# A change to a kernel

A Trainium2 kernel in Tile for eight cores. Each change is traced through the code before it is run; then its result is given, and at the end why.

## The reference

~~~python
import numpy as np
import jax
import jax.numpy as jnp
def _softmax(x, axis=-1):
    return jax.nn.softmax(x, axis=axis)
def _gelu(x):
    return jax.nn.gelu(x, approximate=True)
def _silu(x):
    return jax.nn.silu(x)
def _sigmoid(x):
    return jax.nn.sigmoid(x)
def _layernorm(x, axis=-1, eps=1e-05):
    m = jnp.mean(x, axis=axis, keepdims=True)
    v = jnp.var(x, axis=axis, keepdims=True)
    return (x - m) / jnp.sqrt(v + eps)
def _scatter_add(tgt, idx, src, axis=0):
    return tgt.at[idx].add(src)
def _segment_sum(src, seg, n):
    return jax.ops.segment_sum(src, seg, n)
kernel_name = 'mk_vit_tower_cls_d1_tok_img256_r4_b2dc70'
def setup_float32(seed: int=0):
    np.random.seed(seed)
    _w = jnp.asarray
    def _rec_inputs():
        import jax
        import jax.numpy as jnp
        _rk = jax.random.key(0)
        x = -0.00016672 + 0.999947 * jax.random.normal(jax.random.fold_in(_rk, 1), (128, 3, 224, 224), jnp.float32)
        cls_tok = 0.02 * jax.random.normal(jax.random.fold_in(_rk, 5), (1, 1, 64), jnp.float32)
        return (x, cls_tok)
    x, cls_tok = _rec_inputs()
    def _L0_tok_setup():
        import jax, jax.numpy as jnp
        import numpy as np
        PATCH = 16
        key = jax.random.key(0)
        k1, k2, k3 = jax.random.split(key, 3)
        B, C, H, Wd = (64, 3, 96, 96)
        E = 64
        pdim = PATCH * PATCH * C
        x = jax.random.normal(k1, (B, C, H, Wd), dtype=jnp.float32)
        W = jax.random.normal(k2, (E, pdim), dtype=jnp.float32) * pdim ** (-0.5)
        b = jax.random.normal(k3, (E,), dtype=jnp.float32) * 0.01
        return {'x': x, 'W': W, 'b': b}
    _L0_tok_all = _L0_tok_setup()
    _L0_tok_in = {k: v for k, v in _L0_tok_all.items() if k in ('W', 'b')}
    del _L0_tok_all
    def _L0_attn_setup():
        import jax, jax.numpy as jnp
        import numpy as np
        key = jax.random.key(0)
        k1, k2, k3 = jax.random.split(key, 3)
        d = 64
        x = jax.random.normal(k1, (8, 512, d), dtype=jnp.float32)
        Wq = jax.random.normal(k2, (d, d), dtype=jnp.float32) * d ** (-0.5)
        Wk = jax.random.normal(k3, (d, d), dtype=jnp.float32) * d ** (-0.5)
        return {'x': x, 'Wq': Wq, 'Wk': Wk}
    _L0_attn_all = _L0_attn_setup()
    _L0_attn_in = {k: v for k, v in _L0_attn_all.items() if k in ('Wq', 'Wk')}
    del _L0_attn_all
    def _L0_ffn_setup():
        import jax, jax.numpy as jnp
        import numpy as np
        E = 8
        K = 2
        D = 64
        H = 128
        DOUT = 64
        EPS = 1e-05
        key = jax.random.key(0)
        ks = jax.random.split(key, 9)
        s = 0.02
        return {'x': jax.random.normal(ks[0], (4, 2048, D), jnp.float32), 'gamma': 1.0 + 0.05 * jax.random.normal(ks[1], (D,), jnp.float32), 'beta': 0.05 * jax.random.normal(ks[2], (D,), jnp.float32), 'Wr': 0.01 * jax.random.normal(ks[3], (D, E), jnp.float32), 'br': jnp.zeros((E,), jnp.float32), 'W1': s * jax.random.normal(ks[4], (E, D, H), jnp.float32), 'b1': s * jax.random.normal(ks[5], (E, H), jnp.float32), 'W2': s * jax.random.normal(ks[6], (E, H, DOUT), jnp.float32), 'b2': s * jax.random.normal(ks[7], (E, DOUT), jnp.float32)}
    _L0_ffn_all = _L0_ffn_setup()
    _L0_ffn_in = {k: v for k, v in _L0_ffn_all.items() if k in ('gamma', 'beta', 'Wr', 'br', 'W1', 'b1', 'W2', 'b2')}
    del _L0_ffn_all
    return {'x': x, 'cls_tok': cls_tok, 'L0_tok_W': _L0_tok_in['W'], 'L0_tok_b': _L0_tok_in['b'], 'L0_attn_Wq': _L0_attn_in['Wq'], 'L0_attn_Wk': _L0_attn_in['Wk'], 'L0_ffn_gamma': _L0_ffn_in['gamma'], 'L0_ffn_beta': _L0_ffn_in['beta'], 'L0_ffn_Wr': _L0_ffn_in['Wr'], 'L0_ffn_br': _L0_ffn_in['br'], 'L0_ffn_W1': _L0_ffn_in['W1'], 'L0_ffn_b1': _L0_ffn_in['b1'], 'L0_ffn_W2': _L0_ffn_in['W2'], 'L0_ffn_b2': _L0_ffn_in['b2']}
def reference_float32(x, cls_tok, L0_tok_W, L0_tok_b, L0_attn_Wq, L0_attn_Wk, L0_ffn_gamma, L0_ffn_beta, L0_ffn_Wr, L0_ffn_br, L0_ffn_W1, L0_ffn_b1, L0_ffn_W2, L0_ffn_b2):
    import jax
    import jax.numpy as jnp
    def _L0_tok_ref(x, W, b):
        import jax, jax.numpy as jnp
        import numpy as np
        PATCH = 16
        B, C, H, Wd = x.shape
        p = PATCH
        nH, nW = (H // p, Wd // p)
        patches = x.reshape(B, C, nH, p, nW, p)
        patches = patches.transpose(0, 2, 4, 1, 3, 5)
        patches = patches.reshape(B, nH * nW, C * p * p)
        return jnp.einsum('bnk,ek->bne', patches, W) + b
    def _L0_attn_ref(x, Wq, Wk):
        import jax, jax.numpy as jnp
        import numpy as np
        d = x.shape[-1]
        scale = d ** (-0.5)
        q = jnp.einsum('bnd,ed->bne', x, Wq)
        k = jnp.einsum('bnd,ed->bne', x, Wk)
        sim = jnp.einsum('bid,bjd->bij', q, k) * scale
        attn = jax.nn.softmax(sim, axis=-1)
        out = jnp.einsum('bij,bjd->bid', attn, x)
        return out
    def _L0_ffn_ref(x, gamma, beta, Wr, br, W1, b1, W2, b2):
        import jax, jax.numpy as jnp
        import numpy as np
        E = 8
        K = 2
        D = 64
        H = 128
        DOUT = 64
        EPS = 1e-05
        mu = jnp.mean(x, axis=-1, keepdims=True)
        var = jnp.mean(jnp.square(x - mu), axis=-1, keepdims=True)
        xn = (x - mu) * jax.lax.rsqrt(var + EPS) * gamma + beta
        logits = jnp.einsum('bsd,de->bse', xn, Wr) + br
        top_vals, top_idx = jax.lax.top_k(logits, K)
        w = jax.nn.softmax(top_vals, axis=-1)
        w_full = jnp.einsum('bsk,bske->bse', w, jax.nn.one_hot(top_idx, E, dtype=w.dtype))
        y = jnp.zeros(x.shape[:-1] + (DOUT,), x.dtype)
        for e in range(E):
            h = jax.nn.gelu(jnp.einsum('bsd,dh->bsh', xn, W1[e]) + b1[e], approximate=False)
            y_e = jnp.einsum('bsh,hd->bsd', h, W2[e]) + b2[e]
            y = y + y_e * w_full[..., e, None]
        return y
    h = _L0_tok_ref(x, L0_tok_W, L0_tok_b)
    h = jnp.concatenate([jnp.broadcast_to(cls_tok, (h.shape[0], 1, h.shape[2])), h], axis=1)
    h = h + _L0_attn_ref(_layernorm(h, axis=-1), L0_attn_Wq, L0_attn_Wk)
    h = h + _L0_ffn_ref(_layernorm(h, axis=-1), L0_ffn_gamma, L0_ffn_beta, L0_ffn_Wr, L0_ffn_br, L0_ffn_W1, L0_ffn_b1, L0_ffn_W2, L0_ffn_b2)
    return h
_drawn_inputs = setup_float32
def setup_float32(seed=0):
    import zlib
    import numpy as np
    out = dict(_drawn_inputs(seed))
    spreads = {'L0_ffn_br': (0.0, 0.365)}
    factors = {'cls_tok': 3.915,
     'L0_tok_b': 3.084,
     'L0_ffn_gamma': 8.0,
     'L0_ffn_beta': 8.0,
     'L0_ffn_Wr': 6.459,
     'L0_ffn_W1': 4.409,
     'L0_ffn_b1': 8.0,
     'L0_ffn_W2': 4.367,
     'L0_ffn_b2': 11.761}
    for name, (base, spread) in spreads.items():
        noise = np.random.default_rng([zlib.crc32(name.encode()), seed]).standard_normal(out[name].shape)
        drawn = base * np.exp(spread * noise) if base else spread * noise
        out[name] = jnp.asarray(drawn.astype(out[name].dtype))
    for name, factor in factors.items():
        out[name] = (out[name] * factor).astype(out[name].dtype)
    return out
def setup_inputs():
    return {k: jnp.asarray(v).astype(jnp.bfloat16) for k, v in setup_float32(0).items()}
def reference(**inputs):
    out = reference_float32(**{k: v.astype(jnp.float32) for k, v in inputs.items()})
    return jax.tree.map(lambda v: v.astype(jnp.bfloat16), out)
~~~

## The kernel

This version passes the check below. Parts that the changes do not touch are left out, as marked.

~~~python
import random
import numpy as np
import ml_dtypes
import concourse.bass as bass
import concourse.tile as tile
from concourse import mybir
from concourse.libnrt import logical_to_physical_core_id, PhysicalAddress
from concourse.replica_groups import get_dma_mask_from_physical
BF = mybir.dt.bfloat16
F32 = mybir.dt.float32
F32R = mybir.dt.float32r
ACT = mybir.ActivationFunctionType
OP = mybir.AluOpType
# ... lines 14 to 18 left out
N = 197
T = 8 * N
# ... lines 21 to 23 left out
class Op:
    def __init__(self, eng, dur, fn, deps=(), alloc=None, free=None, pri=0, rel=0.0):
        self.eng, self.dur, self.fn, self.deps = eng, dur, fn, [d for d in deps if d is not None]
        self.alloc, self.free = alloc or {}, free or {}
        self.pri, self.rel = pri, rel
        self.t0 = self.end = None
def list_schedule(ops, banks, start, seed):
# ... lines 31 to 33 left out
    for op in ops:
        op.t0 = op.end = None
        op.p2 = op.pri + amp * rng.gauss(0, 1)
        op.ids = {}
        op.nd = len(op.deps)
    succ = {}
    for op in ops:
        for d in op.deps:
            succ.setdefault(id(d), []).append(op)
    eng = {}
    idle = {k: [(start, i) for i in range(n)] for k, n in banks.items()}
    held = {}
    ready = [(i, op) for i, op in enumerate(ops) if op.nd == 0]
    idx = {id(op): i for i, op in enumerate(ops)}
    rdy = {id(op): op.rel for op in ops}
    left = len(ops)
    while left:
        best = None
        for i, op in ready:
            t = max(rdy[id(op)], eng.get(op.eng, start))
            ok = True
            for k, n in op.alloc.items():
# ... lines 56 to 66 left out
        _, t, i, op = best
        op.t0, op.end = t, t + op.dur
        eng[op.eng] = op.end
        for k, n in op.alloc.items():
            idle[k].sort()
            op.ids[k] = [b_[1] for b_ in idle[k][:n]]
            del idle[k][:n]
        for k, bs in op.free.items():
            for src, j in bs:
# ... lines 76 to 82 stand in the diff
                ready.append((idx[id(o2)], o2))
        left -= 1
    return max(o.end for o in ops)
def _consts():
    c = np.zeros((128, 780), np.float32)
    eye = np.eye(128, dtype=np.float32)
    c[:, 0:128] = eye
    blk = np.zeros((128, 128), np.float32)
    blk[0:64, 0:64] = 1.0 / 64
# ... lines 92 to 103 left out
def kernel(tc, ins, outs):
    nc = tc.nc
    with nc.allow_low_precision("bf16 intermediates"):
        _kernel(tc, ins, outs)
def _kernel(tc, ins, outs):
    nc = tc.nc
    x = ins["x"]
    out = outs[0]
    PE, V, S, G, SP = nc.tensor, nc.vector, nc.scalar, nc.gpsimd, nc.sync
# ... lines 113 to 115 left out
    with st:
        cp = st.enter_context(tc.sbuf_pool(name="cp", bufs=1))
        sa = ExitStack()
        xp = sa.enter_context(tc.sbuf_pool(name="xp", bufs=2))
        wk = sa.enter_context(tc.sbuf_pool(name="wk", bufs=4))
        pm = sa.enter_context(tc.psum_pool(name="pm", bufs=1))
# ... lines 122 to 127 left out
        def bank(dt=F32, n=512, pk="m"):
            op = cur[0]
            if op is None:
                i = cur[1] % 8
                cur[1] += 1
            else:
                i = op.ids[pk][op.k.get(pk, 0)]
                op.k[pk] = op.k.get(pk, 0) + 1
            return pools[pk].tile([128, n], dt, name=f"{pk}{i}")
        def keep_warm(k, t_):
            for _ in range(k):
                PE.matmul(t_[:, 0:256], Wm[:, 0:128], Wm[:, 0:256], start=True, stop=True)
        ET = mybir.EngineType
        sa.enter_context(tc.manual_schedule(engines={ET.PE, ET.Activation, ET.DVE, ET.Pool, ET.SP}))
        S.preload_act_table_set("natural_log_exp_and_others")
        Wn = cp.tile([64, 4, 1024], BF, name="Wn")
        C = cp.tile([128, 780], BF, name="C")
        SP.dma_start(Wn[:, 0, 0:768], ins["L0_tok_W"][:, :])
        S.dma_start(C[:], ctab[:, :])
        I = C[:, 0:128]
        Cblk = C[:, 128:256]
        Oblk = C[:, 256:384]
        Isel = [C[:, 384:448], C[:, 448:512]]
        gam = cp.tile([128, 1], BF, name="gam")
        bet = cp.tile([64, 1], BF, name="bet")
        Wqk = cp.tile([64, 2, 64], BF, name="Wqk")
        W1r = cp.tile([128, 8, 128], BF, name="W1r")
        W2 = cp.tile([128, 8, 64], BF, name="W2")
        Wrr = cp.tile([128, 8], BF, name="Wrr")
        b1r = cp.tile([8, 128], BF, name="b1r")
        b2r = cp.tile([8, 64], BF, name="b2r")
        brr = cp.tile([1, 8], BF, name="brr")
        brow = cp.tile([1, 2, 2, 64], BF, name="brow")
        xo = [[xp.tile([128, 14, 2, 14, 16], BF, name=f"x{col}") for col in range(2)] for o in range(2)]
        def zero(t_, eng):
            dst = t_[:].rearrange("p a b c d -> p a (b c d)")
            if eng is V:
                V.tensor_copy(dst, Z0[:].unsqueeze(1).to_broadcast([128, 14, 448]))
            else:
                S.activation(dst.bitcast(F32), Z0[:].bitcast(F32).unsqueeze(1).to_broadcast([128, 14, 224]), ACT.Copy)
        def load(o):
            n = 0
            for rp in range(2):
                for col in range(2):
                    for r in (2 * rp, 2 * rp + 1):
                        img = 4 * o + r + 8 * col
                        for c in range(3):
                            eng = G if n % 4 == 3 else SP
                            n += 1
                            eng.dma_start(
# ... lines 178 to 184 left out
        S.activation(Wn[:, :, 768:1024].bitcast(F32), Z0[0:64, 0:256].bitcast(F32).unsqueeze(1).to_broadcast([64, 4, 128]),
                     ACT.Copy)
        brow = cp.tile([1, 2, 2, 64], BF, name="brow")
        G.dma_start(brow[:, 0], ins["L0_tok_b"][:].unsqueeze(0).unsqueeze(0).to_broadcast([1, 2, 64]))
        G.dma_start(brow[:, 1], ins["cls_tok"][0].unsqueeze(0).to_broadcast([1, 2, 64]))
        G.dma_start(Wqk[:, 0, :], ins["L0_attn_Wq"][:, :])
        G.dma_start(Wqk[:, 1, :], ins["L0_attn_Wk"][:, :])
        load(0)
        wtile = bank()
# ... lines 194 to 197 left out
        WT = cp.tile([128, 32, 64], BF, name="WT")
        Wv = Wn[:].rearrange("e r (cp q) -> e q (r cp)", q=32)
        for k in range(4):
            wtp = bank()
            for i in range(8):
                PE.matmul(wtp[:, 64 * i:64 * i + 64], Wv[:, 8 * k + i, :], C[0:64, 0:64], start=True, stop=True)
            dst = WT[:, 8 * k:8 * k + 8, :].rearrange("p a b -> p (a b)")
            if k % 2:
                S.copy(dst, wtp[:])
            else:
                V.tensor_copy(dst, wtp[:])
        keep_warm(9, wtile)
        bps = bank()
        for i in range(2):
            PE.matmul(bps[:, i:i + 1], brow[:, i].rearrange("o r e -> o (r e)"), C[0:1, 580:581], start=True, stop=True,
                      skip_group_check=True)
# ... lines 214 to 217 left out
        atp = bank()
        for h in range(2):
            sl = slice(64 * h, 64 * h + 64)
            PE.matmul(atp[sl, 0:64], Wqk[:, 1, :], Wqk[:, 0, :], start=True, stop=True)
            V.tensor_scalar(AT[sl, sl], atp[sl, 0:64], 0.125, None, OP.mult)
        acp = bank()
        PE.matmul(acp[:, 0:128], Cblk, AT[:], start=True, stop=True)
        ACR = cp.tile([128, 128], F32R, name="ACR")
        V.tensor_copy(ACR[:], acp[:, 0:128])
        zero(xo[1][0], S)
        zero(xo[1][1], S)
        load(1)
        for h in range(2):
            sl = slice(64 * h, 64 * h + 64)
            SP.dma_start(gam[sl, :], ins["L0_ffn_gamma"][:].unsqueeze(1))
            SP.dma_start(W1r[sl, :, :], ins["L0_ffn_W1"].rearrange("e d h -> d e h"))
            G.dma_start(Wrr[sl, :], ins["L0_ffn_Wr"][:, :])
        SP.dma_start(bet[:], ins["L0_ffn_beta"][:].unsqueeze(1))
        SP.dma_start(W2[:], ins["L0_ffn_W2"].rearrange("e h d -> h e d"))
        G.dma_start(b1r[:], ins["L0_ffn_b1"][:, :])
        G.dma_start(b2r[:], ins["L0_ffn_b2"][:, :])
        G.dma_start(brr[:], ins["L0_ffn_br"][:].unsqueeze(0))
        eps1 = cp.tile([128, 1], F32, name="eps1")
        eps2 = cp.tile([128, 1], F32, name="eps2")
        V.memset(eps1[:], EPS)
# ... lines 243 to 250 stand in the diff
        for q in range(4):
            hT = cp.tile([128, 2, N], F32R, name=f"hT{q}")
            V.tensor_copy(hT[:, :, 0:1], cls[:].unsqueeze(1).to_broadcast([128, 2, 1]))
            hTs.append(hT)
        xhT = cp.tile([128, T], BF, name="xhT")
        h2T = cp.tile([128, T], BF, name="h2T")
        ops = []
        def add(eng, dur, fn, deps=(), alloc=0, free=0, pri=0, rel=0.0):
            if not isinstance(alloc, dict):
                alloc = {"m": alloc} if alloc else {}
            if not isinstance(free, dict):
                free = {"m": [free] if isinstance(free, tuple) else list(free)} if free else {}
            op = Op(eng, dur, fn, deps, alloc, free, pri, rel)
            ops.append(op)
            return op
        SL = 4
        def patch(qs, rel, pri):
            st_ = {}
            last = first = None
            for t0 in range(0, 32, SL):
                def f(t0=t0):
                    if t0 == 0:
                        for q in qs:
                            for g in range(2):
                                st_[q, g] = bank()
                        if len(qs) == 1:
                            st_["w"] = bank()
                    for t in range(t0, t0 + SL):
                        if len(qs) == 1 and t % 2 == 0:
                            for k in range(2):
                                r = 2 * (1 - qs[0] % 2) + k
                                PE.matmul(
                                    st_["w"][64 * k:64 * k + 64, 0:392], Wm[32 * r:32 * r + 32, 0:64],
                                    Z0[32 * r:32 * r + 32, 0:392], start=True, stop=True,
                                    tile_position=(32 * r, 64 * k), skip_group_check=True,
                                )
                        for col in range(2):
                            for q in qs:
                                o, rp = divmod(q, 2)
                                for g in range(2):
                                    r = 2 * rp + g
                                    PE.matmul(
# ... lines 293 to 298 left out
                last = add("P", 0.163 * SL + 0.1, f, [last], alloc=(3 if len(qs) == 1 else 4) if t0 == 0 else 0,
                           free=(first, 2) if len(qs) == 1 and t0 == 28 else 0, pri=pri, rel=rel)
                first = first or last
            return last, st_, {(q, g): (first, 2 * i + g) for i, q in enumerate(qs) for g in range(2)}
        def unit(q, gs, pt_, pri):
# ... lines 304 to 311 left out
            def A(*a, **k):
                return add(*a, pri=pri, **k)
            ev = []
            for i, g in enumerate(gs):
                if i == 0:
                    ev.append(A("A", 0.31, lambda g=g: S.activation(
                        hT[:, g, 1:N], epb[q, g][:, 0:196], ACT.Identity, bias=biasf[:]), [dep], free=epf[q, g]))
                else:
                    ev.append(A("D", 0.33, lambda g=g: V.tensor_scalar(
                        hT[:, g, 1:N], epb[q, g][:, 0:196], biasf[:], None, OP.add), [dep], free=epf[q, g]))
            def layernorm(tag, srcs, deps, eps, scale, dst):
# ... lines 323 to 331 left out
                oS = A("A", 0.05 + 0.33 * f, fS, [oC], free=(oC, 0))
# ... lines 333 to 347 left out
                return A("D", 0.06 + 0.42 * f, lambda: V.tensor_tensor(
                    dst(), D[tag + "c"][:, 0:W], D[tag + "r"][:, 0:W], OP.mult), [oE, oC2], free=(oC2, 0))
# ... lines 350 to 373 left out
            for g in range(ng):
                def fS(g=g):
                    sps = [bank() for h in range(2)]
                    D["s", g] = sps
                    for b in range(2):
                        for h in range(2):
                            sl = slice(64 * h, 64 * h + 64)
                            PE.matmul(sps[h][0:99, b * N:(b + 1) * N], D["xnT"][sl, g, 98 * b:98 * b + 99],
                                      D["gT"][sl, g, :], start=True, stop=True)
                oS = A("P", 0.45, fS, [ogT] + ([oR[0][0]] if g else []), alloc=2)
# ... lines 384 to 393 left out
            for g in range(ng):
                def fST(g=g):
                    stp = [bank() for h in range(2)]
                    D["t", g] = stp
                    for b in range(2):
                        for h in range(2):
                            sl = slice(64 * h, 64 * h + 64)
# ... lines 401 to 403 left out
                for h in range(2):
# ... lines 405 to 412 left out
                    oN = A("P", 0.4, fN, [oST0, oR[g][h]])
                    def fX(g=g, h=h):
                        pt = wk.tile([128, 2, N], BF, name="pt", bufs=16)
                        S.activation(pt[0:99].rearrange("p b n -> p (b n)"), D["t", g][h][0:99, 0:394], ACT.Exp)
                        D["p", g, h] = pt
                    oEx.append(A("A", 0.38, fX, [oN], free=(oST0, h)))
            def fDA(g):
                if g == 0:
                    D["dn"] = bank()
                    D["av"] = bank()
                for dst, lhs in ((D["dn"], None), (D["av"], D["xn"])):
                    for b, k in ((0, 98), (1, 99)):
                        for h in range(2):
                            sl = slice(64 * h, 64 * h + 64)
                            PE.matmul(dst[sl, g * N:(g + 1) * N],
                                      C[0:k, 580:644] if lhs is None else lhs[0:k, g, b, sl], D["p", g, h][0:k, b, :],
                                      start=(b == 0), stop=(b == 1), skip_group_check=True)
            oDA = []
            for g in range(ng):
                oDA.append(A("P", 0.8, lambda g=g: fDA(g), oEx + [oxn] + oDA, alloc=2 if g == 0 else 0))
# ... lines 433 to 435 left out
            oLd = A("A", 0.05 + 0.33 * f, fLd, oDA, free=(oDA[0], 0))
# ... lines 437 to 440 left out
            def fU():
                D["u"] = wk.tile([128, 394], F32R, name="u")
                V.tensor_tensor(D["u"][:, 0:W], D["av"][:, 0:W], D["rd"][:, 0:W], OP.mult)
            oU = A("D", 0.06 + 0.42 * f, fU, [oRd], free=(oDA[0], 1))
            lo = 394 * q + N * g0
            cs = slice(lo, lo + W)
            oX2 = layernorm("b", lambda: [hTf, D["u"][:, 0:W]], [oU], eps2, 1.0 + EPS, lambda: xhrT[:, cs])
            A("G", 0.4 + 0.4 * f, lambda: G.tensor_copy(xhT[:, cs], xhrT[:, cs].bitcast(F32)), [oX2])
            A("G", 0.4 + 0.8 * f, lambda: G.tensor_tensor(
                h2T[:, cs], D["u"][:, 0:W].bitcast(F32), hTf.bitcast(F32), OP.add), [oU])
# ... lines 451 to 453 left out
        brb = cp.tile([128, 8], F32, name="brb")
        Bm = cp.tile([64, 8, 64], BF, name="Bm")
        def f_w1g():
            gamf = cp.tile([128, 1], F32, name="gamf")
            V.tensor_copy(gamf[:], gam[:])
            V.tensor_scalar(W1g[:], W1r[:], gamf[:], None, OP.mult)
            for h in range(2):
                sl = slice(64 * h, 64 * h + 64)
                V.tensor_scalar(WrP[sl, 8 * h:8 * h + 8], Wrr[sl, :], gamf[sl, :], None, OP.mult)
        fps = {}
        def f_fold_pe():
            fp = fps[0] = bank()
            for e in range(8):
                PE.matmul(fp[:, e:e + 1], W1r[0:64, e, :], bet[:], start=(e == 0), stop=False, skip_group_check=True)
            PE.matmul(fp[:, 0:8], b1r[:], C[0:8, 0:8], start=False, stop=True, skip_group_check=True)
            fp2 = fps[1] = fp[:, 16:24]
            PE.matmul(fp2[:, 0:8], bet[:].to_broadcast([64, 128]), Wrr[0:64, :], start=True, stop=False)
            PE.matmul(fp2[:, 0:8], C[0:1, 580:708], brr[:], start=False, stop=True)
            fp3 = fps[2] = fp[:, 64:128]
            PE.matmul(fp3[0:64, 0:64], C[0:8, 516:580], b2r[:], start=True, stop=True)
        def f_fold_dve():
            V.tensor_copy(b1p[:], fps[0][:, 0:8])
            V.tensor_copy(brb[:], fps[1][:, 0:8])
            b2rep = cp.tile([64, 64], BF, name="b2rep")
            V.tensor_copy(b2rep[:], fps[2][0:64, 0:64])
            V.tensor_tensor(
                Bm[:], C[0:64, 708:716].unsqueeze(2).to_broadcast([64, 8, 64]),
                b2rep[:].unsqueeze(1).to_broadcast([64, 8, 64]), OP.mult,
# ... lines 482 to 488 stand in the diff
            def tl(nm, shp=(8,)):
                return cp.tile([128, 9] + list(shp), F32, name=nm, bufs=1)[:, 0:nI]
            def bc(a_):
# ... lines 492 to 504 stand in the diff
                return seq[-1]
            L = tl(f"L{g}")
            m1, m2, dd, th, w2 = (tl(f"{n_}{g}", ()) for n_ in ("m1", "m2", "dd", "th", "w2"))
            e1, e2, L2, df = (tl(f"{n_}{g}") for n_ in ("e1", "e2", "L2", "df"))
            w = cp.tile([128, 9, 8], F32, name=f"wful{g}")
# ... lines 510 to 525 stand in the diff
            d(0.26, lambda: V.tensor_reduce(m2, L2, AX.X, OP.max))
            o2 = d(0.15, lambda: V.tensor_tensor(dd, m2, m1, OP.subtract))
            if use_tanh:
                o3 = add("A", 0.15, lambda: S.activation(th, dd, ACT.Tanh, scale=0.5), [o2], pri=-5)
            else:
                o3 = add("A", 0.15, lambda: S.activation(th, dd, ACT.Exp), [o2], pri=pri)
            d(0.2, lambda: V.tensor_tensor(e2, L2, bc(m2), OP.is_equal))
            d(0.2, lambda: V.tensor_tensor(df, e2, e1, OP.subtract))
            if use_tanh:
                d(0.2, lambda: V.tensor_scalar(w2, th, 0.5, 0.5, OP.mult, OP.add), deps=[o3])
            else:
                d(0.2, lambda: V.tensor_scalar(w2, th, 1.0, None, OP.add), deps=[o3])
                d(0.2, lambda: V.reciprocal(w2, w2))
                d(0.2, lambda: V.tensor_tensor(w2, w2, th, OP.mult))
            d(0.25, lambda: V.tensor_tensor(df, df, bc(w2), OP.mult))
            o4 = d(0.25, lambda: V.tensor_tensor(w[:, 0:nI], e1, df, OP.add))
            d(0.2, lambda: V.tensor_copy(wb[:, 0:8 * nI], w[:, 0:nI].rearrange("p i e -> p (i e)")))
            def f_t():
                tp = D["tp"] = bank(BF, 1024, pk)
                PE.transpose(tp[0:64, 0:128], wb[:, 0:64], I)
                if g == 2:
                    PE.transpose(tp[0:8, 128:256], wb[:, 64:72], I)
            o5 = add("P", 0.3, f_t, [seq[-1]], alloc={pk: 1}, pri=pri)
            def f_c():
                wT = cp.tile([64, 128], BF, name=f"wT{g}")
                V.tensor_copy(wT[:], D["tp"][0:64, 0:128])
                wTs[g] = wT
                if g == 2:
                    wT3 = cp.tile([8, 128], BF, name="wT3")
                    V.tensor_copy(wT3[:], D["tp"][0:8, 128:256])
                    wTs[3] = wT3
            o6 = add("D", 0.2, f_c, [o5], free={pk: [(o5, 0)]}, pri=pri)
            return o4, o6
        def emit(ops, pk, sends=()):
            order = sorted(ops, key=lambda o_: o_.t0)
            busy = {}
            for op in ops:
                for k, bs in op.free.items():
                    for src, j in bs:
                        busy.setdefault((k, src.ids[k][j]), []).append((src.t0, op.end))
            pend = None
            sends = sorted(sends, key=lambda x_: x_[0].end)
            for op in order:
                while sends and sends[0][0].end <= op.t0:
                    sends.pop(0)[1]()
                if op.eng == "P":
                    if pend is not None and op.t0 - pend > 0.25:
                        for i in reversed(range(NBANK[pk])):
                            if all(b_ < pend - 0.3 or a_ > op.t0 + 0.3 for a_, b_ in busy.get((pk, i), [])):
                                keep_warm(round((op.t0 - pend) * 0.65 / 0.13), pools[pk].tile([128, 512], F32, name=f"{pk}{i}"))
# ... lines 576 to 599 left out
        oW = add("D", 0.8, f_w1g, rel=24.0, pri=9)
        oF = add("P", 1.2, f_fold_pe, rel=24.0, pri=9, alloc=1)
        oB = add("D", 1.0, f_fold_dve, [oF], free=(oF, 0), pri=9)
        router(0, "m", [q0, q1, oW, oB], 9, False)
        router(1, "m", [q1, q2, oW, oB], 9, False)
        for op in ops:
            if op.eng == "P":
                op.dur *= PW
        search(ops, {"m": 8}, 7.0, SEED_A, "A")
        emit(ops, "m")
        sa.close()
        sb = st.enter_context(tc.sbuf_pool(name="sb", bufs=1, reuse_waits="tile"))
# ... lines 612 to 625 stand in the diff
                def f_u(e=e, Z=Z):
                    z = Z[0] = bank(F32, 1024, "z").rearrange("p (h n) -> p h n", h=2)
# ... lines 628 to 634 stand in the diff
        accs = {}
        def down(g, wdep, tdep, pri):
            def f_s():
                acc = accs[g] = bank(pk="a").rearrange("p (h f) -> p h f", h=2)
                PE.matmul(acc.rearrange("p h f -> p (h f)"), wTs[g][:], Bm[:].rearrange("p s d -> p (s d)"),
                          start=True, stop=False, skip_group_check=True)
                for h in range(2):
                    for s in range(4):
                        PE.matmul(acc[:, h, 64 * s:64 * s + 64], h2T[:, 512 * g + s:512 * g + 512:4], Isel[h],
                                  start=False, stop=False, skip_group_check=True)
            last = oS = add("P", 1.2, f_s, [tdep], alloc={"a": 1}, pri=pri)
            ids = [oS]
            for ep in range(4):
                for h in range(2):
                    X = {}
                    def f_y(ep=ep, h=h, X=X):
                        Y = X[0] = bank(pk="y").rearrange("p (e s d) -> p e s d", e=2, s=4)
                        for ei in range(2):
# ... lines 653 to 695 stand in the diff
                for arm in tc.SwitchCoreId([mybir.EngineType.Pool, mybir.EngineType.SP], n=256):
                    lg = arm.logical
                    r = lg % 8
                    base = lg - r
                    ph = [logical_to_physical_core_id(base + k, arm.node_id_4) for k in range(8)]
                    if r != 0:
                        mask = get_dma_mask_from_physical(int(arm) % 128, ph[0])
                        pa_ = PhysicalAddress.from_phys(ph[0], node_id=arm.node_id_4)
                        cc.remote_dma(recv[g][:, r], outsb[g][:], remote_sem=cc.sems[g],
                                      pid=pa_.pnc, routing_id=pa_.rid, dma_engine_mask=mask)
                    else:
# ... lines 707 to 732 stand in the diff
            search(ops, {"z": 2, "y": 3, "a": 1}, 0.0, SEED_B, "B")
            with tc.manual_schedule(engines={ET.PE, ET.Activation, ET.DVE, ET.Pool, ET.SP}):
                emit(ops, "y", [(ends[g], lambda g=g: send(g)) for g in range(4)])
~~~

## The check

Each version is built for the chip and then run in the instruction-level simulator with its race detector on. The run must end, and the outputs must be finite and agree with the reference within bounds. A version can fail by a data race, a semaphore race, a deadlock, NaN or inf, wrong values, a read of memory that it has not written, or a refusal by the build. The simulator fills memory that was never written with NaN and refuses most reads of bytes that still belong to an earlier tile. Tile gives a tile its slot at its first write; tiles of one tag take their slots in the order in which the code first writes them, while other ready work may be reordered; a deadlock over slots is found when the kernel is built.

## Change 1, to the kernel above

~~~diff
--- before.py
+++ after.py
@@ -76,7 +76,7 @@
                 idle[k].append((op.end, src.ids[k][j]))
         ready.remove((i, op))
         for o2 in succ.get(id(op), ()):
-            lat = (0.22 if op.eng == "P" else 0.12) if o2.eng != op.eng else 0.0
+            lat = (0.22 if op.eng == "P" else 0.12) if o2.eng != op.eng else 0.0 if op.eng == "P" else 0.13
             rdy[id(o2)] = max(rdy[id(o2)], op.end + lat)
             o2.nd -= 1
             if o2.nd == 0:
@@ -243,8 +243,8 @@
         V.memset(eps2[:], EPS * EPS)
         WrP = cp.tile([128, 128], F32R, name="WrP")
         V.memset(WrP[:].bitcast(F32), 0.0)
-        xhrT = cp.tile([128, T + 64], F32R, name="xhrT")
-        V.memset(xhrT[:, T:T + 64].bitcast(F32), 0.0)
+        xhrT = cp.tile([128, T + 256], F32R, name="xhrT")
+        V.memset(xhrT[:, T:T + 256].bitcast(F32), 0.0)
         CblkR = cp.tile([128, 128], F32R, name="CblkR")
         V.tensor_copy(CblkR[:], Cblk)
         hTs = []
@@ -482,7 +482,8 @@
             )
         ws = {}
         wTs = {}
-        LO = T - 64
+        A0, B0 = 1024, 1320
+        LO = B0 - 64
         def router(g, pk, deps, pri, use_tanh, rel=0.0):
             nI = 9 if g == 2 else 8
             D = {}
@@ -492,13 +493,17 @@
                 return a_.unsqueeze(2).to_broadcast([128, nI, 8])
             def f_pe():
                 lp = D["lp"] = bank(pk=pk)
-                lpv = lp[:, 0:96].rearrange("p (s e) -> p s e", e=16)
-                for s_ in range(4):
-                    PE.matmul(lpv[:, s_, :], xhrT[:, 512 * g + s_:512 * g + 512:4], WrP[:, 0:16], start=True, stop=True)
-                if g == 2:
-                    for h, c0 in ((0, LO), (1, LO - 64)):
-                        PE.matmul(lpv[:, 4 + h, :], xhrT[:, c0:c0 + 128], WrP[:, 0:16], start=True, stop=True)
-            o1 = add("P", 0.6, f_pe, deps, alloc={pk: 1}, pri=pri, rel=rel)
+                lpv = lp[:, 0:288].rearrange("p (s e) -> p s e", e=16)
+                if g < 2:
+                    for s_ in range(4):
+                        PE.matmul(lpv[:, s_, :], xhrT[:, 512 * g + s_:512 * g + 512:4], WrP[:, 0:16], start=True, stop=True)
+                else:
+                    items = [(A0 + s_, 4) for s_ in range(4)] + [(B0 + s_, 4) for s_ in range(4)] + [(LO, 1)]
+                    for i, (c0, k) in enumerate(items):
+                        for h in range(2):
+                            c1 = c0 - 64 * k * h
+                            PE.matmul(lpv[:, 2 * i + h, :], xhrT[:, c1:c1 + 127 * k + 1:k], WrP[:, 0:16], start=True, stop=True)
+            o1 = add("P", 1.4 if g == 2 else 0.6, f_pe, deps, alloc={pk: 1}, pri=pri, rel=rel)
             seq = [o1]
             def d(dur, fn, free=0, deps=()):
                 seq.append(add("D", dur, fn, [seq[-1]] + list(deps), free={pk: [(o1, 0)]} if free else 0, pri=pri))
@@ -510,16 +515,18 @@
             wb = cp.tile([128, 72], BF, name=f"wb{g}")
             ws[g] = w
             def f_l():
-                lpv = D["lp"][:, 0:96].rearrange("p (s e) -> p s e", e=16)
-                V.tensor_tensor(
-                    L[:, 0:8].rearrange("p (h s) e -> p h s e", h=2),
-                    lpv[:, 0:4, :].rearrange("p s (h e) -> p h s e", h=2),
-                    brb[:].unsqueeze(1).unsqueeze(1).to_broadcast([128, 2, 4, 8]), OP.add)
-                if g == 2:
+                lpv = D["lp"][:, 0:288].rearrange("p (s e) -> p s e", e=16)
+                if g < 2:
+                    V.tensor_tensor(
+                        L[:, 0:8].rearrange("p (h s) e -> p h s e", h=2),
+                        lpv[:, 0:4, :].rearrange("p s (h e) -> p h s e", h=2),
+                        brb[:].unsqueeze(1).unsqueeze(1).to_broadcast([128, 2, 4, 8]), OP.add)
+                else:
                     for h in range(2):
                         sl = slice(64 * h, 64 * h + 64)
-                        V.tensor_tensor(L[sl, 8], lpv[sl, 4 + h, 8 * h:8 * h + 8], brb[sl, :], OP.add)
-            d(0.16, f_l, free=1)
+                        V.tensor_tensor(L[sl], lpv[sl, h:18:2, 8 * h:8 * h + 8],
+                                        brb[sl, :].unsqueeze(1).to_broadcast([64, 9, 8]), OP.add)
+            d(0.28 if g == 2 else 0.16, f_l, free=1)
             d(0.26, lambda: V.tensor_reduce(m1, L, AX.X, OP.max))
             d(0.26, lambda: V.tensor_tensor(e1, L, bc(m1), OP.is_equal))
             d(0.26, lambda: V.scalar_tensor_tensor(L2, e1, -1e30, L, OP.mult, OP.add))
@@ -612,14 +619,13 @@
         for k, nm in (("z", "pz"), ("y", "py"), ("a", "pa")):
             pools[k] = st.enter_context(tc.psum_pool(name=nm, bufs=1, reuse_waits="tile"))
         hm = sb.tile([128, 8, 2, T], BF, name="hm")
-        outsb = [cp.tile([128, 2, 256], BF, name=f"os{g}") for g in range(3)]
-        outsb.append(cp.tile([128, 64], BF, name="os3"))
-        recv = [cp.tile([128, 8, 2, 256], BF, name=f"rv{g}") for g in range(3)]
-        recv.append(cp.tile([128, 8, 64], BF, name="rv3"))
+        WO = (512, 512, 320, 256)
+        outsb = [cp.tile([128, w_], BF, name=f"os{g}") for g, w_ in enumerate(WO)]
+        recv = [cp.tile([128, 8, w_], BF, name=f"rv{g}") for g, w_ in enumerate(WO)]
         ops.clear()
         GL = {}
         def up(g):
-            lo, hi = (512 * g, 512 * g + 512) if g < 3 else (1536, T)
+            lo, hi = ((0, 512), (512, A0), (A0, B0), (B0, T))[g]
             n = hi - lo
             for e in range(8):
                 Z = {}
@@ -628,7 +634,7 @@
                     for h in range(2):
                         sl = slice(64 * h, 64 * h + 64)
                         PE.matmul(z[:, h, 0:n], W1g[sl, e, :], xhT[sl, lo:hi], start=True, stop=True)
-                oU = add("P", n * 0.00083 + 0.1, f_u, alloc={"z": 1}, pri=0)
+                oU = add("P", n * 0.00083 + 0.17, f_u, alloc={"z": 1}, pri=0)
                 def f_g(e=e, Z=Z):
                     S.activation(hm[:, e, :, lo:hi], Z[0][:, :, 0:n], ACT.Gelu, bias=b1p[:, e:e + 1])
                 GL[g, e] = add("A", 0.145 + 2 * n * 0.000833, f_g, [oU], free={"z": [(oU, 0)]}, pri=1)
@@ -653,43 +659,90 @@
                             for s in range(4):
                                 PE.matmul(Y[:, ei, s, :], hm[:, 2 * ep + ei, h, 512 * g + s:512 * g + 512:4],
                                           W2[:, 2 * ep + ei, :], start=True, stop=True, skip_group_check=True)
-                    oY = add("P", 0.55, f_y, [GL[g, 2 * ep], GL[g, 2 * ep + 1]], alloc={"y": 1}, pri=pri)
+                    oY = add("P", 0.48, f_y, [GL[g, 2 * ep], GL[g, 2 * ep + 1]], alloc={"y": 1}, pri=pri)
                     def f_w(ep=ep, h=h, X=X):
-                        wy = X[1] = sb.tile([128, 2, 4, 64], BF, name="wy", bufs=4)
+                        wy = X[1] = sb.tile([128, 2, 4, 64], BF, name="wy", bufs=8)
                         wv = ws[g][:, 4 * h:4 * h + 4, 2 * ep:2 * ep + 2].rearrange("p s e -> p e s")
                         V.tensor_tensor(wy[:], X[0], wv.unsqueeze(3).to_broadcast([128, 2, 4, 64]), OP.mult)
                     oW = add("D", 0.61, f_w, [oY, wdep], free={"y": [(oY, 0)]}, pri=pri)
                     def f_p(X=X):
-                        V.tensor_tensor(X[1][:, 0], X[1][:, 0], X[1][:, 1], OP.add)
-                    oP = add("D", 0.2, f_p, [oW], pri=pri)
+                        G.tensor_tensor(X[1][:, 0], X[1][:, 0], X[1][:, 1], OP.add)
+                    oP = add("G", 0.6, f_p, [oW], pri=pri)
                     def f_i(ep=ep, h=h, X=X):
                         PE.matmul(accs[g][:, h, :], I, X[1][:, 0].rearrange("p s d -> p (s d)"),
                                   start=False, stop=(ep == 3), skip_group_check=True)
                     ids.append(add("P", 0.22, f_i, [oP, oS], pri=pri))
-            return add("D", 0.6, lambda: V.tensor_copy(outsb[g][:], accs[g]), ids, free={"a": [(oS, 0)]}, pri=pri)
-        def down3(wdep, tdep, pri):
-            X = {}
-            def f_y():
-                acc = X["a"] = bank(pk="a").rearrange("p (h f) -> p h f", h=2)
-                Y = X["y"] = bank(pk="y").rearrange("p (e d) -> p e d", e=8)
-                PE.matmul(acc[:, 0, 0:64], wTs[3][:], b2r[:], start=True, stop=False, skip_group_check=True)
-                for h in range(2):
-                    sl = slice(64 * h, 64 * h + 64)
-                    PE.matmul(acc[sl, 0, 0:64], h2T[:, LO:T], Isel[h], start=False, stop=False, skip_group_check=True)
+            return add("D", 0.6, lambda: V.tensor_copy(outsb[g][:], accs[g].rearrange("p h f -> p (h f)")), ids, free={"a": [(oS, 0)]}, pri=pri)
+        def down_packed(g, base, i0, left, wdep, tdep, pri):
+            ks = slice(8 * i0, 8 * i0 + 32)
+            def f_s():
+                acc = accs[g] = bank(pk="a")
+                PE.matmul(acc[:, 0:256], wTs[2][ks, :], Bm[ks, i0:i0 + 4].rearrange("p s d -> p (s d)"),
+                          start=True, stop=False, skip_group_check=True)
+                if left:
+                    PE.matmul(acc[:, 256:320], wTs[3][:], b2r[:], start=True, stop=False, skip_group_check=True)
+                for s in range(4):
+                    for h in range(2):
+                        PE.matmul(acc[64 * h:64 * h + 64, 64 * s:64 * s + 64], h2T[:, base + s:base + 256:4], Isel[h],
+                                  start=False, stop=False, skip_group_check=True)
+                if left:
+                    for h in range(2):
+                        PE.matmul(acc[64 * h:64 * h + 64, 256:320], h2T[:, LO:LO + 64], Isel[h], start=False, stop=False,
+                                  skip_group_check=True)
+            oS = add("P", 1.2, f_s, [tdep], alloc={"a": 1}, pri=pri)
+            ids = [oS]
+            gu = 2 if left else 3
+            def piece(gels, f_y, wview, f_i, dur):
+                X = {}
+                def f_y_():
+                    X[0] = bank(pk="y")
+                    f_y(X[0])
+                oY = add("P", dur, f_y_, gels, alloc={"y": 1}, pri=pri)
+                def f_w():
+                    X[1] = sb.tile([128, 512], BF, name="wy", bufs=8)
+                    wv, n0 = wview()
+                    k = n0 // 64
+                    V.tensor_tensor(X[1][:].rearrange("p (e s d) -> p e s d", s=k, d=64),
+                                    X[0].rearrange("p (e s d) -> p e s d", s=k, d=64),
+                                    wv.unsqueeze(3).to_broadcast([128, 8 // k, k, 64]), OP.mult)
+                oW = add("D", 0.61, f_w, [oY, wdep], free={"y": [(oY, 0)]}, pri=pri)
+                oP = oW
+                if left:
+                    oP = add("G", 0.6, lambda: G.tensor_tensor(X[1][:, 0:256], X[1][:, 0:256], X[1][:, 256:512], OP.add),
+                             [oW], pri=pri)
+                ids.append(add("P", 0.22 if left else 0.44, lambda: f_i(X[1]), [oP, oS], pri=pri))
+            for ep in range(4):
+                def f_y(Y, ep=ep):
+                    Y = Y.rearrange("p (e s d) -> p e s d", e=2, s=4)
+                    for ei in range(2):
+                        for s in range(4):
+                            for h in range(2):
+                                PE.matmul(Y[64 * h:64 * h + 64, ei, s, :], hm[:, 2 * ep + ei, h, base + s:base + 256:4],
+                                          W2[:, 2 * ep + ei, :], start=True, stop=True, skip_group_check=True)
+                def f_i(wy, ep=ep):
+                    for ei in range(1 if left else 2):
+                        PE.matmul(accs[g][:, 0:256], I, wy[:, 256 * ei:256 * ei + 256],
+                                  start=False, stop=(ep == 3), skip_group_check=True)
+                piece([GL[gu, 2 * ep], GL[gu, 2 * ep + 1]], f_y,
+                      lambda ep=ep: (ws[2][:, i0:i0 + 4, 2 * ep:2 * ep + 2].rearrange("p s e -> p e s"), 256), f_i, 0.6)
+            if left:
+                def f_y(Y):
+                    Y = Y.rearrange("p (e d) -> p e d", e=8)
                     for e in range(8):
-                        PE.matmul(Y[sl, e, :], hm[:, e, h, LO:T], W2[:, e, :], start=True, stop=True,
+                        for h in range(2):
+                            PE.matmul(Y[64 * h:64 * h + 64, e, :], hm[:, e, h, LO:LO + 64], W2[:, e, :], start=True, stop=True,
+                                      skip_group_check=True)
+                def f_i(wy):
+                    for e in range(4):
+                        PE.matmul(accs[g][:, 256:320], I, wy[:, 64 * e:64 * e + 64], start=False, stop=(e == 3),
                                   skip_group_check=True)
-            oY = add("P", 1.3, f_y, [tdep] + [GL[g_, e] for e in range(8) for g_ in (2, 3)], alloc={"y": 1, "a": 1}, pri=pri)
-            def f_w():
-                wy = X["w"] = sb.tile([128, 8, 64], BF, name="wy", bufs=4)
-                V.tensor_tensor(wy[:], X["y"], ws[2][:, 8, :].unsqueeze(2).to_broadcast([128, 8, 64]), OP.mult)
-            oW = add("D", 0.61, f_w, [oY, wdep], free={"y": [(oY, 0)]}, pri=pri)
-            def f_i():
-                for e in range(8):
-                    PE.matmul(X["a"][:, 0, 0:64], I, X["w"][:, e, :], start=False, stop=(e == 7), skip_group_check=True)
-            oI = add("P", 0.5, f_i, [oW], pri=pri)
-            return add("D", 0.2, lambda: V.tensor_copy(outsb[3][:], X["a"][:, 0, 0:64]), [oI], free={"a": [(oY, 0)]}, pri=pri)
+                piece([GL[2, e] for e in range(8)], f_y,
+                      lambda: (ws[2][:, 8, :].unsqueeze(2), 64), f_i, 0.6)
+            n = 320 if left else 256
+            return add("D", 0.1 + n * 0.00104, lambda: V.tensor_copy(outsb[g][:], accs[g][:, 0:n]), ids,
+                       free={"a": [(oS, 0)]}, pri=pri)
         ov = out.rearrange("(rh b) n d -> rh (b n) d", rh=16)
+        ovh = out.rearrange("(r h b) n d -> h r (b n) d", h=2, r=8)
         with tc.collective(replica_groups=[list(range(8))], shared_outs=[r_[:] for r_ in recv], sems=4) as cc:
             state = {"first": True}
             def send(g):
@@ -707,26 +760,33 @@
                         inc = sum(bin(get_dma_mask_from_physical(ph[k], ph[0])).count("1") for k in range(1, 8))
                         if state["first"]:
                             cc.wait_entry_barrier(synchronizes=[r_[:] for r_ in recv])
-                        if g < 3:
+                        if g < 2:
                             def dst(lo, hi):
                                 return ov[lo:hi, 512 * g:512 * g + 512, :].rearrange("rh (p s) d -> p rh (s d)", s=4)
-                            SP.dma_start(dst(0, 2), outsb[g][:])
+                            SP.dma_start(dst(0, 2), outsb[g][:].rearrange("p (h f) -> p h f", h=2))
                             cc.wait_inc(cc.sems[g], inc, acquire=[recv[g][:]])
-                            SP.dma_start(dst(2, 16), recv[g][:, 1:8].rearrange("p r h f -> p (r h) f"))
+                            SP.dma_start(dst(2, 16), recv[g][:, 1:8].rearrange("p r (h f) -> p (r h) f", h=2))
                         else:
-                            ovh = out.rearrange("(r h b) n d -> h r (b n) d", h=2, r=8)
+                            base = A0 if g == 2 else B0
                             for h in range(2):
-                                sl = slice(64 * h + 24, 64 * h + 64)
-                                SP.dma_start(ovh[h, 0, 1536:T, :], outsb[g][sl, :])
+                                sl = slice(64 * h, 64 * h + 64)
+                                SP.dma_start(ovh[h, 0, base:base + 256, :].rearrange("(p s) d -> p (s d)", s=4), outsb[g][sl, 0:256])
+                                if g == 2:
+                                    SP.dma_start(ovh[h, 0, base + 256:B0, :], outsb[g][64 * h + 24:64 * h + 64, 256:320])
                             cc.wait_inc(cc.sems[g], inc, acquire=[recv[g][:]])
                             for h in range(2):
-                                sl = slice(64 * h + 24, 64 * h + 64)
-                                SP.dma_start(ovh[h, 1:8, 1536:T, :].rearrange("r t d -> t r d"), recv[g][sl, 1:8])
+                                sl = slice(64 * h, 64 * h + 64)
+                                SP.dma_start(ovh[h, 1:8, base:base + 256, :].rearrange("r (p s) d -> p r (s d)", s=4),
+                                             recv[g][sl, 1:8, 0:256])
+                                if g == 2:
+                                    SP.dma_start(ovh[h, 1:8, base + 256:B0, :].rearrange("r t d -> t r d"),
+                                                 recv[g][64 * h + 24:64 * h + 64, 1:8, 256:320])
                 state["first"] = False
             r2w, r2t = router(2, "y", [], 2, True, rel=2.0)
             for g in range(4):
                 up(g)
-            ends = [down(0, None, None, 2), down(1, None, None, 3), down(2, r2w, r2t, 4), down3(r2w, r2t, 5)]
+            ends = [down(0, None, None, 2), down(1, None, None, 3), down_packed(2, A0, 0, True, r2w, r2t, 4),
+                    down_packed(3, B0, 4, False, r2w, r2t, 5)]
             for op in ops:
                 if op.eng == "P":
                     op.dur *= PW
~~~

### Trace

1. Hunks in order.
- `lat`: same-engine latency in the schedule model.
- `xhrT`: pad grows from 64 to 256 columns, with its memset.
- `A0, B0 = 1024, 1320`, `LO` = 1256.
- `router`: logits bank uses 288 columns; group 2 gets 9 items × 2 halves; `f_l` is rewritten for it.
- `outsb`/`recv`: widths 512, 512, 320, 256.
- `up`: ranges; `down`: `wy` bufs 8, pair add moved to Pool.
- `down3` is replaced by `down_packed`, for groups 2 and 3, on tags `a`, `y`, `wy`.
- `send`: output DMAs re-cut; `ends` rebuilt.

2. Scheduler latency. It alters only `rdy`, hence `t0`. Tile still supplies the waits for data dependencies, so this line can affect order but not values by itself.

3. Router reads. T = 1576. Item `(A0+s_, 4)`: h=0 starts at 1024+s, h=1 at 1024+s−256 = 768+s. Row 64+p of h=1 is column 768+s+4(64+p) = 1024+s+4p, the token that row p of h=0 has. The last B0 item is s=3, h=0: 1323 to 1323+509 = 1832 = T+256, exactly the tile width; `V.memset(xhrT[:, T:T + 256]...)` wrote the pad. `(LO,1)`: 1256:1384 and 1192:1320. All reads are inside initialised columns.

4. Router bank. 18 slots × 16 = 288 fp32 columns, under 512. Each matmul has start=True, stop=True and no later accumulation, so clearing of other slots' bits is harmless. `lpv[sl, h:18:2, 8*h:8*h+8]` is nine slots 2i+h, the shape of `L[sl]` [64,9,8]. The VectorE instruction has one PSUM input and one SBUF input, `brb`, both starting at the same partition, 0 or 64. Legal and consistent.

5. Transposed weights. `wb` columns are 8i+e, so `wTs[2]` rows 0:32 are items 0–3, rows 32:64 items 4–7, and `wTs[3]` is item 8. `ks` is 0:32 for i0=0 and 32:64 for i0=4; operands of the bias matmul start together at 0 or 32, legal row tiles. `Bm[ks, i0:i0+4]` has 256 columns, as `acc[:, 0:256]`.

6. Does the row tile at 32 in group 3 collide with the following K=128 matmuls in the same bank? The Trainium skill's PSUM page warns of different row tiles of one tiling mode writing into one bank and quadrant together. The next matmuls read `h2T[:, ...]`, all 128 rows, including the busy row group. That is not two disjoint row tiles of one mode, so the warned case is not shown here.

7. Space. `recv` before: 3·8192+1024 = 25600 B; after: 8·1600·2 = 25600 B. `outsb` is 3200 B both times. `xhrT` adds 768 B and `wy` 4096 B. The growth is small and the total cannot be formed from the printed lines.

8. `up`: n = 512, 512, 296, 256, contiguous over 0:1576. Group 2's pieces read `hm` 1024:1280 and 1256:1320, inside `up(2)`; group 3 reads 1320:1576, inside `up(3)`. `gu` names the right gelus.

9. `wy`. In-place `G.tensor_tensor` touches SBUF only, legal for Pool; each Q7 core handles the same 16 partitions of both inputs and the output. `[128, 512]` and `[128,2,4,64]` have equal size. Could eight slots deadlock? A ninth write must wait until one of the eight held slots is released by its piece's identity matmul, which, after the first group, needs the `a` bank freed by an earlier `outsb` copy on VectorE. Two gelus take about 2 µs and release two pieces, so a backlog of nine ahead of that copy looks unlikely; the emission order itself cannot be computed by hand, so a small doubt remains.

10. Pieces. For ep=0..3, `wv` is [128,2,4], broadcast over 64: matches Y (e,s,d). For the left piece, k=1 and `ws[2][:, 8, :].unsqueeze(2)` is [128,8,1], matching (e,1,d). The Pool add folds experts 0–3 with 4–7, then four 64-wide matmuls finish the sum. Without `left`, two 256-wide matmuls sum both experts. Arithmetic closes.

11. The accumulator bank for group 2 (`left` true). `accs[g] = bank(pk="a")` is [128,512] fp32: one 2 KiB bank. Issued in order:
- `PE.matmul(acc[:, 0:256], wTs[2][ks, :], ... start=True, stop=False ...)` writes the weighted b2 bias into columns 0:256 and sets their bits.
- `PE.matmul(acc[:, 256:320], wTs[3][:], b2r[:], start=True, stop=False ...)` writes columns 256:320 of the same bank, with all 128 output partitions.

Does the second start disturb the first group? The Trainium skill's PSUM page states that a first_mm matmul clears the bits of the whole 2 KiB bank over every quadrant it writes, leaving data alone. So bits of 0:256 go to clear on all four quadrants while the bias data stays.

12. Follow it. The next matmul into 0:256 is s=0, h=0: `acc[0:64, 0:64]`, `start=False`. Bits are clear, so it overwrites the bias with the h2T residual and sets the bits. s=0, h=1 does the same for partitions 64–127; by s=3 all of columns 0:256 are overwritten. Later identity matmuls add correctly onto the residual. Columns 256:320 keep their bits and bias. PE writes land in program order, so this happens on every schedule. `skip_group_check=True` is set on both, so a group check is asked to stay silent.

13. Size. For tokens 1024–1279 of each half, the term Σ w_full·b2 is absent. b2 has std 0.02·11.761 ≈ 0.235 before bf16; top-2 weights sum to one, so the lost term is about 0.17 to 0.23 per element, on 256 of 1576 tokens, against outputs of order one. This is far above bf16 rounding; the exact bounds are left out. Values remain finite.

14. Group 3: only one start=True, covering all 128 partitions; the rest accumulate. `down` for groups 0 and 1 likewise has one start. Clean.

15. Sends. `recv[g][:, r]` and `outsb[g][:]` agree at [128, w]. `ovh[h, 0, base:base+256]` splits to 64 rows × 256, and the left part 1280:1320 is 40 rows, partitions 64h+24 to 64h+63, tokens LO+24 = 1280 on. `cc.wait_inc(cc.sems[g], inc, acquire=...)` still precedes every `recv` read, one semaphore per group. No new ordering gap.

16. Weighing. The one certain fault is step 11's second start in a shared bank, silently dropping the b2 bias for group 2's 256 packed tokens. The slot-deadlock doubt of step 9 is only possible. Forecast: finite outputs that miss the reference.

Verdict before the run: it gives wrong values (chance of passing: 5 in 100).

### Result

The version gave wrong values.

~~~text
AssertionError: relative error 2.478114e-02 > 2e-2
assert 0.024781140387591622 < 0.02
~~~

## Trying a fix

Steps 11 and 12 found it: the second `start=True`, on `acc[:, 256:320]`, costs columns 0:256 their `b2` bias. The message's relative error 0.02478 against 0.02 fits the finite loss on 256 tokens in step 13. The bank needs one start, on its first matmul.

~~~diff
--- before.py
+++ after.py
@@ -681,5 +681,5 @@
                           start=True, stop=False, skip_group_check=True)
                 if left:
-                    PE.matmul(acc[:, 256:320], wTs[3][:], b2r[:], start=True, stop=False, skip_group_check=True)
+                    PE.matmul(acc[:, 256:320], wTs[3][:], b2r[:], start=False, stop=False, skip_group_check=True)
                 for s in range(4):
                     for h in range(2):
~~~

The first matmul spans 128 partitions, so its start clears the whole bank's bits. Columns 256:320 are then clear: the unstarted bias matmul overwrites them, and 0:256 keep bits and bias. `f_fold_pe` already relies on this for columns 1 to 7. No tile, slot or instruction is added. The remaining risk is a smaller value error hidden behind this one; the recounted row, item and token indices agree, so it weighs little. Chance of passing: 94 in 100.

The patched version passed the check.

The run confirms that changing one flag brings the outputs within bounds; the patched version was not run on a chip. This cures the fault: columns 0:256 keep their bits, and columns 256:320 overwrite because the first start cleared theirs. No wait is added, and the packing, the `wy` slots and the Pool add all stay. The size of the remaining error is not printed.

## Why change 1 failed

The deciding rule is from the Trainium skill's PSUM page: a starting matmul clears the written-bits, not the data, of the whole bank in each quadrant it writes. Before the change, `down3` took its own `a` allocation with one start, and the start in `down(2, ...)` covered its whole bank.

A chip would be harmed: that page measures this silent overwrite on trn2.

`f_fold_pe` also starts several groups in one bank, but each ends before the next starts.

The trace in hindsight. The forecast was right, by the true cause: steps 11 and 12 decide it. One flaw: step 9's "Two gelus take about 2 µs and release two pieces" holds for groups 0 and 1 (2 × 0.998). In `down_packed`, group 2's gelus last 0.145 + 592 × 0.000833 = 0.638 in the schedule model, so two take about 1.28 and release one piece, the last two the left piece as well. Step 13's "outputs of order one" was a guess; the miss was narrow. Step 9's slot doubt is settled by the build, where such a deadlock is found: the failing and the patched version keep the eight `wy` slots, and both ran to the comparison. Step 6's row-tile doubt has no printed chip run; the patched version keeps that matmul for group 3.

To carry over. When a change packs a second accumulating region into a PSUM bank, list every `start=True` by bank and quadrant, and check whether any earlier region still has a matmul without start to come.
